# A change to a kernel

A Trainium2 kernel in Tile for eight cores. Each change is traced through the code before it is run; then its result is given, and at the end why.

## The inputs

From the reference program:

~~~python
kernel_name = 'mk_sandwich_d1_jaxref_r4_6669b2'
~~~

The reference program's inputs, by name, type and shape, before any split over the cores:

~~~text
L0_attn_x: bfloat16 [8, 512, 256]
L0_attn_w_q: bfloat16 [256, 1024]
L0_attn_w_kv: bfloat16 [256, 2048]
L0_attn_w_out: bfloat16 [1024, 256]
L0_attn_b_out: bfloat16 [256]
L0_attn_scale: bfloat16 [1, 16, 1, 1]
L0_ffn_w1_w: bfloat16 [1024, 256]
L0_ffn_w1_s: bfloat16 [1024]
L0_ffn_w2_w: bfloat16 [1024, 256]
L0_ffn_w2_s: bfloat16 [1024]
L0_ffn_h1_w: bfloat16 [1024, 1024]
L0_ffn_h1_s: bfloat16 [1024]
L0_ffn_h2_w: bfloat16 [1024, 1024]
L0_ffn_h2_s: bfloat16 [1024]
L0_ffn_w3_w: bfloat16 [256, 1024]
L0_ffn_w3_s: bfloat16 [256]
~~~

## The kernel

This version passes the check below.

~~~python
import concourse.bass as bass
from concourse import mybir
from concourse.masks import make_identity
AF = mybir.ActivationFunctionType
ALU = mybir.AluOpType
BF = mybir.dt.bfloat16
F32 = mybir.dt.float32
SHARD = ("core_a", "core_b", "hbm")
ALL = [list(range(8))]
PSUM = bass.MemoryType.PSUM
ENG = mybir.EngineType
def input_shard_spec():
    return {
        "L0_attn_x": (SHARD, None, None),
        "L0_ffn_w1_w": (SHARD, None),
        "L0_ffn_w2_w": (SHARD, None),
        "L0_ffn_h1_w": (SHARD, None),
        "L0_ffn_h2_w": (SHARD, None),
        "L0_ffn_w3_w": (None, SHARD),
    }
def kernel(tc, ins, outs):
    nc = tc.nc
    I = {k.replace("L0_", ""): v[tuple(slice(None) for _ in v.shape)] for k, v in ins.items()}
    out = outs[0]
    from contextlib import ExitStack
    with ExitStack() as ctx:
        cst = ctx.enter_context(tc.tile_pool(name="cst", bufs=1))
        x_sb = cst.tile([128, 4, 256], BF, name="x_sb")
        x_d = I["attn_x"][0].rearrange("(t p) d -> p t d", p=128)
        nc.sync.dma_start(out=x_sb[:, 0:2, :], in_=x_d[:, 0:2, :])
        nc.scalar.dma_start(out=x_sb[:, 2:4, :], in_=x_d[:, 2:4, :])
        wq = cst.tile([128, 2, 1024], BF, name="wq")
        wk = cst.tile([128, 2, 1024], BF, name="wk")
        wv = cst.tile([128, 2, 1024], BF, name="wv")
        wq_d = I["attn_w_q"].rearrange("(k p) n -> p k n", p=128)
        wkv_d = I["attn_w_kv"].rearrange("(k p) n -> p k n", p=128)
        nc.sync.dma_start(out=wq[:, :, 0:512], in_=wq_d[:, :, 0:512])
        nc.scalar.dma_start(out=wk[:, :, 0:512], in_=wkv_d[:, :, 0:512])
        nc.sync.dma_start(out=wv[:, :, 0:512], in_=wkv_d[:, :, 1024:1536])
        nc.sync.dma_start(out=wq[:, :, 512:1024], in_=wq_d[:, :, 512:1024])
        nc.sync.dma_start(out=wk[:, :, 512:1024], in_=wkv_d[:, :, 512:1024])
        nc.sync.dma_start(out=wv[:, :, 512:1024], in_=wkv_d[:, :, 1536:2048])
        raw12 = cst.tile([128, 512], BF, name="raw12")
        rawh1 = cst.tile([128, 1024], BF, name="rawh1")
        rawh2 = cst.tile([128, 1024], BF, name="rawh2")
        raw3 = cst.tile([128, 2, 128], BF, name="raw3")
        nc.sync.dma_start(out=raw12[:, 0:256], in_=I["ffn_w1_w"])
        nc.sync.dma_start(out=raw12[:, 256:512], in_=I["ffn_w2_w"])
        nc.sync.dma_start(out=rawh1[:], in_=I["ffn_h1_w"])
        nc.sync.dma_start(out=rawh2[:], in_=I["ffn_h2_w"])
        nc.sync.dma_start(out=raw3[:], in_=I["ffn_w3_w"].rearrange("(a p) i -> p a i", p=128))
        wo = cst.tile([128, 8, 256], BF, name="wo")
        nc.sync.dma_start(out=wo[:], in_=I["attn_w_out"].rearrange("(k p) n -> p k n", p=128))
        ident = cst.tile([128, 128], BF, name="ident")
        make_identity(nc, ident[:])
        scl = cst.tile([128, 16], BF, name="scl")
        nc.gpsimd.dma_start(out=scl[:], in_=I["attn_scale"].rearrange("a h b c -> (a b c) h").to_broadcast([128, 16]))
        srow = cst.tile([34, 128], BF, name="srow")
        for n, nm in enumerate(("w1_s", "w2_s", "h1_s", "h2_s")):
            nc.sync.dma_start(out=srow[n * 8:n * 8 + 8, :], in_=I["ffn_" + nm].rearrange("(a p) -> a p", p=128))
        nc.sync.dma_start(out=srow[32:34, :], in_=I["ffn_w3_s"].rearrange("(a p) -> a p", p=128))
        bo = cst.tile([128, 256], BF, name="bo")
        nc.gpsimd.memset(bo[:], 0.0)
        nc.sync.dma_start(out=bo[0:1, :], in_=I["attn_b_out"].rearrange("(a n) -> a n", a=1))
        warm = cst.tile([128, 512], BF, name="warm")
        nc.vector.memset(warm[:], 0.0)
        ones1 = cst.tile([128, 128], BF, name="ones1")
        nc.vector.memset(ones1[:], 1.0)
        sel2 = cst.tile([128, 2], BF, name="sel2")
        nc.vector.memset(sel2[:], 0.0)
        nc.vector.memset(sel2[0:64, 0:1], 1.0)
        nc.vector.memset(sel2[64:128, 1:2], 1.0)
        nhalf = cst.tile([128, 4], F32, name="nhalf")
        nc.vector.memset(nhalf[:], -0.5)
        rbs = [cst.tile([128, 4, 128], BF, name=f"rb{i}") for i in range(2)]
        for t in rbs:
            nc.gpsimd.memset(t[:], 0.0)
        V = cst.tile([128, 4, 16, 65], BF, name="V")
        nc.gpsimd.memset(V[:, :, :, 64:65], 1.0)
        selT = cst.tile([128, 4, 128], BF, name="selT")
        G1 = cst.tile([128, 8, 512], BF, name="G1")
        G2 = cst.tile([128, 8, 1024], BF, name="G2")
        G3 = cst.tile([128, 8, 1280], BF, name="G3")
        loc1 = cst.tile([128, 512], BF, name="loc1")
        loc2 = cst.tile([128, 1024], BF, name="loc2")
        loc3 = cst.tile([128, 1280], BF, name="loc3")
        ev = [cst.tile([128, 8, 256], BF, name=f"ev{t}") for t in range(4)]
        ev.append(cst.tile([64, 8, 256], BF, name="ev4"))
        scol = cst.tile([128, 34], F32, name="scol")
        hs1 = cst.tile([128, 8], F32, name="hs1")
        s12 = cst.tile([128, 8], F32, name="s12")
        qk = ctx.enter_context(tc.tile_pool(name="qk", bufs=1))
        wrk = ctx.enter_context(tc.tile_pool(name="wrk", bufs=2))
        sml = ctx.enter_context(tc.tile_pool(name="sml", bufs=4))
        ps = ctx.enter_context(tc.tile_pool(name="ps", bufs=2, space=PSUM))
        cc = ctx.enter_context(tc.collective(replica_groups=ALL, shared_outs=[G1[:], G2[:], G3[:]] + [e[:] for e in ev], sems=8))
        ctx.enter_context(tc.manual_schedule(engines={ENG.PE, ENG.Activation, ENG.DVE, ENG.Pool}))
        nc.scalar.preload_act_table_set("natural_log_exp_and_others")
        def pj(shape, dt, name):
            return ps.tile(shape, dt, name=name, tag="pj", bufs=3)
        def allgather(i, dst, src):
            cc.remote_dma_broadcast_einops(dst[:], src, remote_sem=cc.sems[i], repeat="R p f -> S p R f")
            cc.wait_inc(cc.sems[i], 16, acquire=[dst[:]])
        OT = [[qk.tile([128, 256], BF, name=f"OT{c}_{p}") for p in range(8)] for c in range(2)]
        wps = ps.tile([128, 512], F32, name="wps", tag="O", bufs=1)
        def warmup(n):
            for _ in range(n):
                nc.tensor.matmul(wps[:], lhsT=ones1[:], rhs=warm[:], start=True, stop=True)
        warmup(7)
        xnT = cst.tile([128, 2, 512], BF, name="xnT")
        raws, sqs, rTs, pts = {}, {}, {}, {}
        qh, kh = [None] * 8, [None] * 8
        def Amm(g, i, tag="pj", lo=0, n=512):
            pp, a = i // 2, i % 2
            w = wk if a else wq
            p = 2 * g + pp
            if (a, p) not in pts:
                pts[a, p] = ps.tile([128, 512], F32, name="pt", tag=tag, bufs=3 if tag == "pj" else 2)
            pt = pts[a, p]
            for k in range(2):
                nc.tensor.matmul(pt[:, lo:lo + n], lhsT=w[:, k, p * 128:(p + 1) * 128], rhs=xnT[:, k, lo:lo + n], start=(k == 0), stop=(k == 1))
        def Aev(g, i):
            pp, a = i // 2, i % 2
            p = 2 * g + pp
            pt = pts.pop((a, p))
            raw = wrk.tile([128, 512], BF, name="raw", bufs=8)
            if g >= 1 and i == 3:
                nc.vector.tensor_copy(out=raw[:], in_=pt[:])
            else:
                nc.scalar.copy(raw[:], pt[:])
            raws[a, p] = raw
            sq = wrk.tile([128, 512], BF, name="sq", bufs=5)
            eng = nc.gpsimd if g >= 1 and i in (0, 1) else nc.vector
            eng.tensor_tensor(out=sq[:], in0=raw[:], in1=raw[:], op=ALU.mult)
            sqs[a, p] = sq
        def A(g, i, tag="pj"):
            Amm(g, i, tag)
            Aev(g, i)
        mv = cst.tile([128, 4, 2], F32, name="mv")
        xn = cst.tile([128, 4, 256], BF, name="xn")
        for c in range(2):
            sts = [sml.tile([128, 6], F32, name="st") for _ in range(2)]
            for t in range(2):
                nc.vector.bn_stats(out=sts[t][:], in_=x_sb[:, 2 * c + t, :])
            for t in range(2):
                nc.vector.bn_aggr(out=mv[:, 2 * c + t, :], in_=sts[t][:])
            for t in (2 * c, 2 * c + 1):
                nc.vector.tensor_scalar(out=xn[:, t, :], in0=x_sb[:, t, :], scalar1=mv[:, t, 0:1], scalar2=None, op0=ALU.subtract)
            tp = pj([128, 2, 256], BF, "tpx")
            for t in range(2):
                for k in range(2):
                    nc.tensor.transpose(tp[:, k, t * 128:(t + 1) * 128], xn[:, 2 * c + t, k * 128:(k + 1) * 128], ident[:])
            nc.scalar.copy(xnT[:, :, c * 256:(c + 1) * 256], tp[:])
            if c == 0:
                Amm(0, 0, "S", 0, 256)
                Amm(0, 1, "S", 0, 256)
        var = cst.tile([128, 4, 1], F32, name="var")
        nc.vector.tensor_scalar(out=var[:], in0=mv[:, :, 1:2], scalar1=1e-5, scalar2=None, op0=ALU.add)
        irs2 = cst.tile([128, 4, 1], F32, name="irs2")
        nc.vector.reciprocal(out=irs2[:], in_=var[:])
        rs = cst.tile([128, 4, 1], F32, name="rs")
        nc.scalar.activation(rs[:], var[:], AF.Ln)
        nc.scalar.activation(rs[:], rs[:], AF.Exp, scale=-0.5)
        rsk = cst.tile([128, 4, 1], F32, name="rsk")
        nc.vector.tensor_scalar(out=rsk[:], in0=rs[:], scalar1=1024.0, scalar2=None, op0=ALU.mult)
        for b in range(4):
            nc.vector.tensor_copy(out=selT[:, b, :].rearrange("p (h d) -> p h d", d=64), in_=ident[:, 2 * b:2 * b + 2].unsqueeze(2).to_broadcast([128, 2, 64]))
        esc = cst.tile([128, 16], F32, name="esc")
        rse = cst.tile([128, 4, 16], F32, name="rse")
        def Bss(g):
            ss = pj([128, 4, 8], F32, "ss")
            for pp in range(2):
                for a in range(2):
                    c = a * 4 + pp * 2
                    for t in range(4):
                        nc.tensor.matmul(ss[:, t, c:c + 2], lhsT=sqs[a, 2 * g + pp][:, t * 128:(t + 1) * 128], rhs=sel2[:], start=True, stop=True)
            sm = sml.tile([128, 4, 8], F32, name="sm")
            nc.vector.tensor_tensor(out=sm[:], in0=ss[:], in1=irs2[:].to_broadcast([128, 4, 8]), op=ALU.mult)
            nc.vector.tensor_scalar(out=sm[:], in0=sm[:], scalar1=1e-24, scalar2=None, op0=ALU.max)
            sms[g] = sm
        sms = {}
        def Brs(g):
            sm = sms.pop(g)
            nc.scalar.activation(sm[:], sm[:], AF.Ln, scale=float(2 ** 20))
            r = sml.tile([128, 4, 8], F32, name="r")
            nc.scalar.activation(r[:], sm[:], AF.Exp, scale=-0.5)
            rb = rbs[g % 2]
            nc.vector.tensor_tensor(out=rb[:, :, 0:4], in0=r[:, :, 0:4], in1=rse[:, :, g * 4:(g + 1) * 4], op=ALU.mult)
            nc.vector.tensor_tensor(out=rb[:, :, 4:8], in0=r[:, :, 4:8], in1=rsk[:].to_broadcast([128, 4, 4]), op=ALU.mult)
        def Btr(g):
            rb = rbs[g % 2]
            tr = pj([128, 512], BF, "tr")
            for t in range(4):
                nc.tensor.transpose(tr[:, t * 128:(t + 1) * 128], rb[:, t, :], ident[:])
            rT = wrk.tile([128, 512], BF, name="rT", bufs=2)
            nc.vector.tensor_copy(out=rT[:], in_=tr[:])
            rTs[g] = rT
        def C(g, pp):
            for a, dst in ((0, qh), (1, kh)):
                p = 2 * g + pp
                bc = pj([128, 512], F32, "bc")
                nc.tensor.matmul(bc[:], lhsT=selT[:, a * 2 + pp, :], rhs=rTs[g][:], start=True, stop=True)
                d = qk.tile([128, 512], BF, name=f"h{a}_{p}")
                nc.vector.tensor_tensor(out=d[:], in0=bc[:], in1=raws[a, p][:], op=ALU.mult)
                dst[p] = d
        vts = {}
        def vmm(hh, t, tag="pj"):
            pt = ps.tile([128, 512], F32, name="pt", tag=tag, bufs=3 if tag == "pj" else 2)
            for k in range(2):
                nc.tensor.matmul(pt[:], lhsT=xnT[:, k, t * 128:(t + 1) * 128], rhs=wv[:, k, hh * 512:(hh + 1) * 512], start=(k == 0), stop=(k == 1))
            vts[hh, t] = pt
        def vev(hh, t):
            dst = V[:, t, hh * 8:(hh + 1) * 8, 0:64]
            src = vts.pop((hh, t))[:].rearrange("p (h d) -> p h d", d=64)
            if hh == 1 or t % 2 == 0:
                nc.vector.tensor_scalar(out=dst, in0=src, scalar1=rs[:, t, :], scalar2=None, op0=ALU.mult)
            else:
                nc.scalar.mul(dst, src, rs[:, t, :])
        def vproj(hh, t):
            vmm(hh, t)
            vev(hh, t)
        UN = [(0, 0), (0, 1), (1, 0), (0, 2), (0, 3), (1, 1), (0, 4), (0, 5), (1, 2), (0, 6), (0, 7), (1, 3), (1, 4), (1, 5), (1, 6), (1, 7)]
        PTs, osbs = {}, {}
        def S(n, jj):
            c, p = UN[n]
            if jj == 0:
                PTs[n] = wrk.tile([128, 2, 2, 2, 256], BF, name="PT", bufs=3)
            s = ps.tile([128, 2, 2, 256], F32, name="S", tag="S", bufs=2)
            for j in range(2):
                for hh in range(2):
                    sl = slice(hh * 64, hh * 64 + 64)
                    jt = jj * 2 + j
                    nc.tensor.matmul(s[:, hh, j, :], lhsT=kh[p][sl, jt * 128:(jt + 1) * 128], rhs=qh[p][sl, c * 256:(c + 1) * 256], start=True, stop=True)
            nc.scalar.activation(PTs[n][:, jj], s[:], AF.Exp)
        def AV(n, tag="O"):
            c, p = UN[n]
            PT = PTs.pop(n)
            osb = wrk.tile([128, 2, 128], BF, name="osb")
            O = ps.tile([128, 2, 2, 65], F32, name="O", tag=tag, bufs=1 if tag == "O" else 3)
            for hh in range(2):
                for t in range(2):
                    for j in range(4):
                        nc.tensor.matmul(O[:, hh, t, :], lhsT=PT[:, j // 2, hh, j % 2, t * 128:(t + 1) * 128], rhs=V[:, j, 2 * p + hh, :], start=(j == 0), stop=(j == 3))
            ri = sml.tile([128, 2, 2, 1], F32, name="ri")
            nc.vector.reciprocal(out=ri[:], in_=O[:, :, :, 64:65])
            nc.vector.tensor_tensor(out=osb[:].rearrange("p t (h d) -> p h t d", d=64), in0=O[:, :, :, 0:64], in1=ri[:].to_broadcast([128, 2, 2, 64]), op=ALU.mult)
            osbs[n] = osb
        def TO(n):
            c, p = UN[n]
            osb = osbs.pop(n)
            tp = pj([128, 256], BF, "tpo")
            for t in range(2):
                nc.tensor.transpose(tp[:, t * 128:(t + 1) * 128], osb[:, t, :], ident[:])
            nc.vector.tensor_copy(out=OT[c][p][:], in_=tp[:])
        def tblocks(dst, blocks):
            tw = pj([128, 1024], BF, "tw")
            n = len(blocks)
            for b, src in enumerate(blocks):
                nc.tensor.transpose(tw[:, b * 128:(b + 1) * 128], src, ident[:])
            nc.vector.tensor_copy(out=dst, in_=tw[:, 0:n * 128])
        def scales():
            ts = pj([128, 34], BF, "ts")
            nc.tensor.transpose(ts[:], srow[:], ident[0:34, 0:34])
            nc.vector.tensor_copy(out=scol[:], in_=ts[:])
            nc.vector.tensor_scalar(out=hs1[:], in0=scol[:, 0:8], scalar1=0.5, scalar2=None, op0=ALU.mult)
            nc.vector.tensor_tensor(out=s12[:], in0=hs1[:], in1=scol[:, 8:16], op=ALU.mult)
            for a in range(2):
                nc.vector.tensor_scalar(out=raw3[:, a, :], in0=raw3[:, a, :], scalar1=scol[:, 32 + a:33 + a], scalar2=None, op0=ALU.mult)
        def W(i):
            if i == 0:
                tblocks(loc1[:], [raw12[:, b * 128:(b + 1) * 128] for b in range(4)])
                allgather(0, G1, loc1[:])
            elif i == 1 or i == 2:
                o = (i - 1) * 512
                tblocks(loc2[:, o:o + 512], [rawh1[:, o + b * 128:o + (b + 1) * 128] for b in range(4)])
                if i == 2:
                    allgather(1, G2, loc2[:])
            elif i == 3:
                tblocks(loc3[:, 0:512], [rawh2[:, b * 128:(b + 1) * 128] for b in range(4)])
            elif i == 4:
                tblocks(loc3[:, 512:1024], [rawh2[:, b * 128:(b + 1) * 128] for b in range(4, 8)])
                tblocks(loc3[:, 1024:1280], [raw3[:, a, :] for a in range(2)])
                allgather(2, G3, loc3[:])
        x2 = cst.tile([128, 4, 256], F32, name="x2")
        xb = cst.tile([128, 4, 256], F32, name="xb")
        xn2T = cst.tile([128, 2, 512], BF, name="xn2T")
        def stats2(srcs, n=2):
            m = sml.tile([128, n, 2], F32, name=f"m{n}")
            sts = [sml.tile([128, 6], F32, name="st") for _ in range(n)]
            for i in range(n):
                nc.vector.bn_stats(out=sts[i][:], in_=srcs[i])
            for i in range(n):
                nc.vector.bn_aggr(out=m[:, i, :], in_=sts[i][:])
            r = sml.tile([128, n, 1], F32, name=f"rst{n}")
            nc.vector.tensor_scalar(out=r[:], in0=m[:, :, 1:2], scalar1=1e-5, scalar2=None, op0=ALU.add)
            nc.gpsimd.tensor_tensor(out=r[:], in0=r[:], in1=nhalf[:, 0:n].unsqueeze(2), op=ALU.pow)
            return m, r
        ys, L = {}, {}
        def OP(c, t):
            if t == 0:
                ys[c] = pj([128, 2, 256], F32, "y")
            y = ys[c]
            for p in range(8):
                nc.tensor.matmul(y[:, t, :], lhsT=OT[c][p][:, t * 128:(t + 1) * 128], rhs=wo[:, p, :], start=(p == 0), stop=False)
            nc.tensor.matmul(y[:, t, :], lhsT=ones1[:], rhs=bo[:], start=False, stop=True)
        def LN(c, step):
            y = ys[c]
            T = 2 * c
            if step == 0:
                L[c] = stats2([y[:, 0, :], y[:, 1, :]])
            elif step == 1:
                m, r = L[c]
                for t in range(2):
                    nc.vector.scalar_tensor_tensor(out=x2[:, T + t, :], in0=y[:, t, :], scalar=r[:, t, :], in1=x_sb[:, T + t, :], op0=ALU.mult, op1=ALU.add)
                mr = sml.tile([128, 2, 1], F32, name="mr")
                nc.vector.tensor_tensor(out=mr[:], in0=m[:, :, 0:1], in1=r[:], op=ALU.mult)
                m2, r2 = stats2([x2[:, T, :], x2[:, T + 1, :]])
                L[c] = (mr, m2, r2)
            elif step == 2:
                mr, m2, r2 = L[c]
                nb = sml.tile([128, 2, 1], F32, name="nb")
                nc.vector.scalar_tensor_tensor(out=nb[:], in0=m2[:, :, 0:1], scalar=-1.0, in1=r2[:], op0=ALU.mult, op1=ALU.mult)
                xn2 = wrk.tile([128, 2, 256], BF, name="xn2")
                if c == 1:
                    nc.scalar.activation(xn2[:, 0, :], x2[:, T, :], AF.Identity, scale=r2[:, 0, :], bias=nb[:, 0, :])
                for t in range(c, 2):
                    nc.vector.tensor_scalar(out=xn2[:, t, :], in0=x2[:, T + t, :], scalar1=r2[:, t, :], scalar2=nb[:, t, :], op0=ALU.mult, op1=ALU.add)
                for t in range(2):
                    nc.gpsimd.tensor_tensor(out=xb[:, T + t, :], in0=x2[:, T + t, :], in1=mr[:, t, :].to_broadcast([128, 256]), op=ALU.subtract)
                L[c] = xn2
            else:
                xn2 = L[c]
                tp = pj([128, 2, 256], BF, "tp2")
                for t in range(2):
                    for k in range(2):
                        nc.tensor.transpose(tp[:, k, t * 128:(t + 1) * 128], xn2[:, t, k * 128:(k + 1) * 128], ident[:])
                nc.scalar.copy(xn2T[:, :, c * 256:(c + 1) * 256], tp[:])
        h = [[[cst.tile([128, 256], BF, name=f"h{l}_{c}_{m}") for m in range(8)] for c in range(2)] for l in range(2)]
        h.append(h[0])
        def w12(c, m):
            cs = slice(c * 256, (c + 1) * 256)
            if m % 2 == 0:
                z = ps.tile([128, 2, 256], F32, name="zz", tag="S", bufs=2)
            else:
                z = pj([128, 2, 256], F32, "zz")
            z1, z2 = z[:, 0, :], z[:, 1, :]
            for k in range(2):
                nc.tensor.matmul(z1, lhsT=G1[:, m, k * 128:(k + 1) * 128], rhs=xn2T[:, k, cs], start=(k == 0), stop=(k == 1))
            for k in range(2):
                nc.tensor.matmul(z2, lhsT=G1[:, m, 256 + k * 128:256 + (k + 1) * 128], rhs=xn2T[:, k, cs], start=(k == 0), stop=(k == 1))
            th = wrk.tile([128, 256], F32, name="th", bufs=3)
            nc.scalar.activation(th[:], z1, AF.Tanh, scale=hs1[:, m:m + 1])
            if m % 2 == 0:
                u = wrk.tile([128, 256], F32, name="u", bufs=3)
                nc.vector.scalar_tensor_tensor(out=u[:], in0=th[:], scalar=1.0, in1=z1, op0=ALU.add, op1=ALU.mult)
                nc.vector.scalar_tensor_tensor(out=h[0][c][m][:], in0=z2, scalar=s12[:, m:m + 1], in1=u[:], op0=ALU.mult, op1=ALU.mult)
            else:
                z2s = wrk.tile([128, 256], BF, name="z2s", bufs=2)
                nc.scalar.mul(z2s[:], z2, s12[:, m:m + 1])
                ub = wrk.tile([128, 256], BF, name="ub", bufs=2)
                nc.vector.scalar_tensor_tensor(out=ub[:], in0=th[:], scalar=1.0, in1=z1, op0=ALU.add, op1=ALU.mult)
                nc.vector.tensor_tensor(out=h[0][c][m][:], in0=z2s[:], in1=ub[:], op=ALU.mult)
        def hid(l, c, ms, lo=0, n=256):
            G = G2 if l == 1 else G3
            ms = list(ms)
            zs = {}
            def mm(m, ks):
                if m not in zs:
                    zs[m] = pj([128, n], F32, "z")
                for k in ks:
                    nc.tensor.matmul(zs[m][:], lhsT=G[:, m, k * 128:(k + 1) * 128], rhs=h[l - 1][c][k][:, lo:lo + n], start=(k == 0), stop=(k == 7))
            for m in ms:
                if m == 0 and len(ms) > 1:
                    mm(0, range(7))
                    mm(1, range(7))
                    mm(0, [7])
                elif m == 1 and 0 in ms:
                    mm(1, [7])
                else:
                    mm(m, range(8))
                col = 8 + l * 8 + m
                nc.scalar.activation(h[l][c][m][:, lo:lo + n], zs[m][:], AF.Gelu, scale=scol[:, col:col + 1])
        fin = cst.tile([128, 4, 256], BF, name="fin")
        yy = {}
        TILES = [(0, 128), (128, 128), (256, 128), (384, 64), (448, 64)]
        def w3(i):
            lo, n = TILES[i]
            t, o = lo // 128, lo % 128
            yy[i] = ps.tile([128, 256], F32, name="y3", tag="S", bufs=2)
            for k in range(8):
                nc.tensor.matmul(yy[i][o:o + n, :], lhsT=h[2][t // 2][k][:, lo % 256:lo % 256 + n], rhs=G3[:, k, 1024:1280], start=(k == 0), stop=(k == 7))
        def fin_ln(i):
            lo, n = TILES[i]
            t, o = lo // 128, lo % 128
            P = slice(o, o + n)
            y = yy[i][P, :]
            st = sml.tile([128, 6], F32, name="st")
            nc.vector.bn_stats(out=st[P], in_=y)
            m = sml.tile([128, 2], F32, name="m1")
            nc.vector.bn_aggr(out=m[P], in_=st[P])
            r = sml.tile([128, 1], F32, name="rst1")
            nc.vector.tensor_scalar(out=r[P], in0=m[P, 1:2], scalar1=1e-5, scalar2=None, op0=ALU.add)
            nc.gpsimd.tensor_tensor(out=r[P], in0=r[P], in1=nhalf[P, 0:1], op=ALU.pow)
            tmp = wrk.tile([128, 256], F32, name="tmp")
            nc.vector.tensor_scalar(out=tmp[P], in0=y, scalar1=m[P, 0:1], scalar2=None, op0=ALU.subtract)
            nc.vector.scalar_tensor_tensor(out=fin[P, t, :], in0=tmp[P], scalar=r[P], in1=xb[P, t, :], op0=ALU.mult, op1=ALU.add)
            e = ev[i][0:n]
            cc.remote_dma_broadcast_einops(e, fin[P, t, :], remote_sem=cc.sems[3 + i], repeat="R p f -> S p R f")
            cc.wait_inc(cc.sems[3 + i], 16, acquire=[e])
            nc.sync.dma_start(out=out[:, lo:lo + n, :].rearrange("r p d -> p r d"), in_=e)
        Amm(0, 0, "S", 256, 256)
        Aev(0, 0)
        Amm(0, 1, "S", 256, 256)
        Aev(0, 1)
        A(0, 2)
        A(0, 3)
        vmm(0, 0, "S")
        vmm(0, 1, "S")
        nc.scalar.activation(esc[:], scl[:], AF.Exp)
        nc.vector.tensor_tensor(out=rse[:], in0=rsk[:].to_broadcast([128, 4, 16]), in1=esc[:].unsqueeze(1).to_broadcast([128, 4, 16]), op=ALU.mult)
        Bss(0)
        Brs(0)
        A(1, 0)
        A(1, 1)
        Btr(0)
        Amm(1, 2)
        C(0, 0)
        vev(0, 1)
        vev(0, 0)
        Aev(1, 2)
        fill = {
            0: [lambda: C(0, 1), lambda: vproj(0, 2)],
            1: [lambda: vproj(0, 3), lambda: A(1, 3)],
            2: [lambda: Bss(1), lambda: Brs(1)],
            3: [lambda: A(2, 0)],
            4: [lambda: Btr(1), lambda: vproj(1, 0)],
            5: [lambda: C(1, 0), lambda: A(2, 1)],
            6: [lambda: C(1, 1), lambda: A(2, 2)],
            7: [lambda: A(2, 3), lambda: vproj(1, 1)],
            8: [lambda: Bss(2), lambda: Brs(2)],
            9: [lambda: A(3, 0)],
            10: [lambda: Btr(2), lambda: vproj(1, 2)],
            11: [lambda: C(2, 0), lambda: A(3, 1)],
            12: [lambda: C(2, 1), lambda: A(3, 2)],
            13: [lambda: A(3, 3), lambda: vproj(1, 3)],
            14: [lambda: Bss(3), lambda: Brs(3)],
            15: [lambda: nc.scalar.preload_act_table_set("exp_and_others"), scales],
            16: [lambda: Btr(3)],
            17: [lambda: C(3, 0)],
            18: [lambda: C(3, 1)],
            19: [lambda: W(0)],
            20: [lambda: W(1)],
            21: [lambda: W(2)],
            22: [lambda: W(3)],
            23: [lambda: W(4)],
            24: [lambda: TO(10), lambda: OP(0, 0)],
            25: [lambda: OP(0, 1)],
            26: [lambda: LN(0, 0)],
            28: [lambda: LN(0, 1)],
            30: [lambda: LN(0, 2)],
            31: [lambda: LN(0, 3)],
        }
        for n in range(16):
            S(n, 0)
            if n < 0:
                S(n, 1)
            for f in fill.get(2 * n, ()):
                f()
            if n >= 0:
                S(n, 1)
            if n >= 2 and n != 12:
                TO(n - 2)
            if n >= 1:
                AV(n - 1)
            for f in fill.get(2 * n + 1, ()):
                f()
        AV(15, "pj")
        TO(14)
        w12(0, 0)
        w12(0, 1)
        TO(15)
        w12(0, 2)
        w12(0, 3)
        w12(0, 4)
        nc.scalar.preload_act_table_set("gelu_and_others")
        OP(1, 0)
        w12(0, 5)
        w12(0, 6)
        w12(0, 7)
        OP(1, 1)
        LN(1, 0)
        LN(1, 1)
        hid(1, 0, range(0, 3))
        LN(1, 2)
        hid(1, 0, range(3, 6))
        LN(1, 3)
        hid(1, 0, range(6, 8))
        w12(1, 0)
        for m in range(1, 8):
            w12(1, m)
            hid(2, 0, [m - 1])
        hid(2, 0, [7])
        hid(1, 1, [0, 1], 0, 128)
        w3(0)
        w3(1)
        fin_ln(0)
        fin_ln(1)
        hid(1, 1, range(2, 8), 0, 128)
        hid(2, 1, range(8), 0, 128)
        hid(1, 1, [0, 1], 128, 128)
        w3(2)
        fin_ln(2)
        hid(1, 1, range(2, 8), 128, 128)
        hid(2, 1, range(8), 128, 64)
        hid(2, 1, [0, 1], 192, 64)
        w3(3)
        fin_ln(3)
        hid(2, 1, range(2, 8), 192, 64)
        w3(4)
        fin_ln(4)
~~~

## The check

Each version is built for the chip and then run in the instruction-level simulator with its race detector on. The run must end, and the outputs must be finite and agree with the reference within bounds. A version can fail by a data race, a semaphore race, a deadlock, NaN or inf, wrong values, a read of memory that it has not written, or a refusal by the build. The simulator fills memory that was never written with NaN and refuses most reads of bytes that still belong to an earlier tile. Tile gives a tile its slot at its first write; tiles of one tag take their slots in the order in which the code first writes them, while other ready work may be reordered; a deadlock over slots is found when the kernel is built.

## Change 1, to the kernel above

~~~diff
--- before.py
+++ after.py
@@ -70,8 +70,6 @@
         nc.vector.memset(sel2[:], 0.0)
         nc.vector.memset(sel2[0:64, 0:1], 1.0)
         nc.vector.memset(sel2[64:128, 1:2], 1.0)
-        nhalf = cst.tile([128, 4], F32, name="nhalf")
-        nc.vector.memset(nhalf[:], -0.5)
         rbs = [cst.tile([128, 4, 128], BF, name=f"rb{i}") for i in range(2)]
         for t in rbs:
             nc.gpsimd.memset(t[:], 0.0)
@@ -212,7 +210,7 @@
         def vev(hh, t):
             dst = V[:, t, hh * 8:(hh + 1) * 8, 0:64]
             src = vts.pop((hh, t))[:].rearrange("p (h d) -> p h d", d=64)
-            if hh == 1 or t % 2 == 0:
+            if hh == 1 or t == 2:
                 nc.vector.tensor_scalar(out=dst, in0=src, scalar1=rs[:, t, :], scalar2=None, op0=ALU.mult)
             else:
                 nc.scalar.mul(dst, src, rs[:, t, :])
@@ -292,8 +290,7 @@
             for i in range(n):
                 nc.vector.bn_aggr(out=m[:, i, :], in_=sts[i][:])
             r = sml.tile([128, n, 1], F32, name=f"rst{n}")
-            nc.vector.tensor_scalar(out=r[:], in0=m[:, :, 1:2], scalar1=1e-5, scalar2=None, op0=ALU.add)
-            nc.gpsimd.tensor_tensor(out=r[:], in0=r[:], in1=nhalf[:, 0:n].unsqueeze(2), op=ALU.pow)
+            nc.gpsimd.tensor_scalar(out=r[:], in0=m[:, :, 1:2], scalar1=1e-5, scalar2=-0.5, op0=ALU.add, op1=ALU.pow)
             return m, r
         ys, L = {}, {}
         def OP(c, t):
@@ -399,8 +396,7 @@
             m = sml.tile([128, 2], F32, name="m1")
             nc.vector.bn_aggr(out=m[P], in_=st[P])
             r = sml.tile([128, 1], F32, name="rst1")
-            nc.vector.tensor_scalar(out=r[P], in0=m[P, 1:2], scalar1=1e-5, scalar2=None, op0=ALU.add)
-            nc.gpsimd.tensor_tensor(out=r[P], in0=r[P], in1=nhalf[P, 0:1], op=ALU.pow)
+            nc.gpsimd.tensor_scalar(out=r[P], in0=m[P, 1:2], scalar1=1e-5, scalar2=-0.5, op0=ALU.add, op1=ALU.pow)
             tmp = wrk.tile([128, 256], F32, name="tmp")
             nc.vector.tensor_scalar(out=tmp[P], in0=y, scalar1=m[P, 0:1], scalar2=None, op0=ALU.subtract)
             nc.vector.scalar_tensor_tensor(out=fin[P, t, :], in0=tmp[P], scalar=r[P], in1=xb[P, t, :], op0=ALU.mult, op1=ALU.add)
@@ -420,34 +416,33 @@
         nc.vector.tensor_tensor(out=rse[:], in0=rsk[:].to_broadcast([128, 4, 16]), in1=esc[:].unsqueeze(1).to_broadcast([128, 4, 16]), op=ALU.mult)
         Bss(0)
         Brs(0)
+        vev(0, 0)
         A(1, 0)
+        vev(0, 1)
         A(1, 1)
         Btr(0)
         Amm(1, 2)
         C(0, 0)
-        vev(0, 1)
-        vev(0, 0)
         Aev(1, 2)
         fill = {
-            0: [lambda: C(0, 1), lambda: vproj(0, 2)],
-            1: [lambda: vproj(0, 3), lambda: A(1, 3)],
-            2: [lambda: Bss(1), lambda: Brs(1)],
-            3: [lambda: A(2, 0)],
-            4: [lambda: Btr(1), lambda: vproj(1, 0)],
-            5: [lambda: C(1, 0), lambda: A(2, 1)],
-            6: [lambda: C(1, 1), lambda: A(2, 2)],
-            7: [lambda: A(2, 3), lambda: vproj(1, 1)],
-            8: [lambda: Bss(2), lambda: Brs(2)],
-            9: [lambda: A(3, 0)],
-            10: [lambda: Btr(2), lambda: vproj(1, 2)],
-            11: [lambda: C(2, 0), lambda: A(3, 1)],
-            12: [lambda: C(2, 1), lambda: A(3, 2)],
-            13: [lambda: A(3, 3), lambda: vproj(1, 3)],
-            14: [lambda: Bss(3), lambda: Brs(3)],
-            15: [lambda: nc.scalar.preload_act_table_set("exp_and_others"), scales],
-            16: [lambda: Btr(3)],
-            17: [lambda: C(3, 0)],
-            18: [lambda: C(3, 1)],
+            0: [lambda: C(0, 1), lambda: A(1, 3), lambda: vproj(0, 2)],
+            1: [lambda: vproj(0, 3), lambda: Bss(1), lambda: Brs(1)],
+            2: [lambda: A(2, 0)],
+            3: [lambda: Btr(1), lambda: vproj(1, 0)],
+            4: [lambda: C(1, 0), lambda: A(2, 1)],
+            5: [lambda: C(1, 1), lambda: A(2, 2)],
+            6: [lambda: A(2, 3)],
+            7: [lambda: Bss(2), lambda: Brs(2), lambda: vproj(1, 1)],
+            8: [lambda: A(3, 0)],
+            9: [lambda: Btr(2), lambda: vproj(1, 2)],
+            10: [lambda: C(2, 0), lambda: A(3, 1)],
+            11: [lambda: C(2, 1), lambda: A(3, 2)],
+            12: [lambda: A(3, 3)],
+            13: [lambda: Bss(3), lambda: Brs(3), lambda: vproj(1, 3)],
+            14: [lambda: nc.scalar.preload_act_table_set("exp_and_others"), scales],
+            15: [lambda: Btr(3)],
+            16: [lambda: C(3, 0)],
+            17: [lambda: C(3, 1)],
             19: [lambda: W(0)],
             20: [lambda: W(1)],
             21: [lambda: W(2)],
~~~

### Trace

1. The hunks in diff order.
   - Hunk 1 drops the `cst` tile `nhalf` [128,4] F32 and its DVE memset.
   - Hunk 2 changes `vev`: the test `hh == 1 or t % 2 == 0` becomes `hh == 1 or t == 2`, so only (0,0) moves from DVE to ACT. It touches `V[:, 0, 0:8, 0:64]`.
   - Hunk 3 (`stats2`) fuses the DVE add and the Pool pow into one Pool `tensor_scalar` from `m` to `r`.
   - Hunk 4 (`fin_ln`) does the same on slice `P`.
   - Hunk 5 puts `vev(0, 0)` and `vev(0, 1)` around `A(1, 0)`, and moves most of `fill` 0..18 earlier. It touches tags pj (3), S (2), raw (8), sq (5), rT (2), `rbs` (2), `V`, `qh`/`kh` and the ACT table loads.

2. Does any reader of `nhalf` remain? Its only uses were `in1=nhalf[:, 0:n].unsqueeze(2)` and `in1=nhalf[P, 0:1]`. Both lines are deleted in hunks 3 and 4. No dangling name is left.

3. `vev(0, 0)` now runs `nc.scalar.mul(dst, src, rs[:, t, :])` with t=0. The source is a PSUM F32 tile, the destination is SBUF bf16, and the scale is a [128,1] F32 operand. The Trainium skill lets ScalarE read PSUM and take a per-partition pointer scale. `rs` is written by `nc.scalar.activation(rs[:], rs[:], AF.Exp, scale=-0.5)`, well before. Tile derives the read-after-write wait from that access. The memset of column 64:65 of `V` is disjoint from 0:64. This closes.

4. The new Pool instruction is `nc.gpsimd.tensor_scalar(out=r[:], in0=m[:, :, 1:2], scalar1=1e-5, scalar2=-0.5, op0=ALU.add, op1=ALU.pow)`.
   - Memory: does it touch PSUM? `m` and `r` come from `sml`, an SBUF pool; `bn_stats` on DVE reads `y` in PSUM. The ban on Pool touching PSUM is respected.
   - Shapes: out and in0 are both [128,n,1]; in `fin_ln` both are [n,1] at the same start partition, 64 for i=4.
   - Operation: the result is (var+1e-5)^-0.5, the same arithmetic as the old pair. The pow op already ran on Pool as a tensor_tensor. The Trainium skill does not say which tensor_scalar ops Pool accepts, so a small residual risk of refusal stays.
   - Written bytes: `bn_aggr(out=m[:, i, :], ...)` fills both columns for each i, and `m[P]` is filled by `bn_aggr(out=m[P], ...)`. Every byte read has been written.

5. Ordering of `r` in `stats2`: the writer is now Pool alone and the readers are DVE (`scalar=r[:, t, :]`) and, for `r2`, ACT. These are cross-engine edges that Tile semaphores. `m` gains a Pool reader, which Tile includes in its release. Pool to Pool: the next Pool users of `mr` read a DVE product, not `r` directly. No unordered pair appears.

6. The S tag has two slots. `vmm(0, 0, "S")` and `vmm(0, 1, "S")` hold both, and `S(0, 0)` needs one. The releases are `vev(0, 0)` and `vev(0, 1)`, now before `A(1, 1)`, hence earlier than `S(0, 0)`. On ACT the order is Ln, Exp of `Brs(0)`, mul (0,0), raw copy, mul (0,1), raw copy. Each depends only on earlier code. No cycle.

7. The pj tag has three slots. Could `Amm(1, 2)` held across `C(0, 0)` jam it? The sequence is tr, pt(1,2), bc, bc. The tr slot is freed by the `rT` copy inside `Btr(0)`, and the preceding pts by their raw copies. At the second bc the live tiles are pt, bc and bc, which is three. pt is then released by `Aev(1, 2)` on ACT. In fill 0, `C(0,1)`, `A(1,3)` and `vproj(0,2)` each free their own tiles. No other hold crosses an allocation in the moved region; `y` begins at fill 24, unmoved.

8. sq has five slots. Group 1 sqs come from `A(1,0)`, `A(1,1)`, `Aev(1,2)` and `A(1,3)` in fill 0. `Bss(1)` in fill 1 follows all four, so `sqs[a, 2 * g + pp]` exists. Group 1's second sq is the sixth and reuses the first, read by `Bss(0)`. Group 2 sqs are written in fills 2, 4, 5 and 6, before `Bss(2)` in 7. Group 3 in 8, 10, 11 and 12, before `Bss(3)` in 13. At most four are pending plus one spare.

9. raw has eight slots. Groups 0 and 1 fill all eight. The ninth, `A(2,0)` in fill 2, reuses the tile read by `C(0,0)`. The tenth in fill 4 reuses (1,0), also read by `C(0,0)`; the eleventh and twelfth need `C(0,1)` from fill 0. The thirteenth, `A(3,0)` in fill 8, needs `C(1,0)` in fill 4. The fifteenth in fill 11 needs `C(1,1)` in fill 5. Every release precedes its reuse in code.

10. `rbs` and rT. `Brs(1)` fill 1, `Btr(1)` fill 3. `Brs(2)` fill 7 rewrites rb0 after `Btr(0)`; `Btr(2)` fill 9. `Brs(3)` fill 13 rewrites rb1 after `Btr(1)`; `Btr(3)` fill 15. rT for g=2 replaces g=0's, last read by `C(0,1)`; g=3 replaces g=1's, last read in fill 5. Columns 8..127 of rb stay zero from the memset.

11. Are `qh`/`kh` ready? The lists hold None until `C` runs.
   - p=1: fill 0, used by `S(1, 0)`.
   - p=2: fill 4 (n=2), used at n=3. p=3: fill 5, used at n=4.
   - p=4: fill 10 (n=5), used at n=6. p=5: fill 11, used at n=7.
   - p=6: fill 16 (n=8), used at n=9. p=7: fill 17, used at n=10.
   All are in time.

12. `V` before `AV`. `AV(0)` is traced at n=1, after `vproj(0,3)` in fill 1 (end of n=0). Heads 8..15 are first read by `AV(6)` (p=4) in n=7. The last writer is `vproj(1,3)` in fill 13, at the end of n=6. The margin is one step, and it closes.

13. Activation tables. The last Ln is `Brs(3)` in fill 13; `preload_act_table_set("exp_and_others")` is now in fill 14. Exp continues in either set, and the Trainium skill places tanh in exp_and_others. ACT order is fixed by the manual schedule, so no Ln lands after the switch.

14. `scales` in fill 14 reads `srow` rows 0..33, all loaded by the five DMAs, and rescales `raw3` long before `W(4)` in fill 23. Its pj tile is released at once by the `scol` copy. `fill.get(18, ())` tolerates the missing key. The collective semaphores and W calls keep their place.

15. Weighing: no step yields a fault. The riskiest new access is the Pool read of `m` with add then pow, closed for data by `bn_aggr(out=m[:, i, :], ...)` and for memory by the SBUF pool `sml`; a refusal of that instruction form is the main residue. The schedule shift keeps each release and producer ahead of its reuse. The forecast is a pass.

Verdict before the run: it passes the check (chance of passing: 91 in 100).

### Result

The version was refused by the build.

~~~text
AssertionError: tensor_scalar on nc.gpsimd: op0=add and op1=pow must each be one of bypass, add, subtract, mult, max, min, is_equal, is_gt, is_ge, is_le, is_lt, the Pool engine's TENSOR_SCALAR op set (neuron-cc: NCC_IXCG966 "Instruction engine check failed (Pool)"; a bit-vector op pair is a Vector-engine-only form there, NCC_IBIR766). not_equal and the bit-vector ops run on nc.vector.tensor_scalar; divide, pow, mod and abs_max on neither engine's tensor_scalar
~~~

## Trying a fix

The message refuses `tensor_scalar` on `nc.gpsimd` with `op0=add` and `op1=pow`: `pow` is outside the Pool engine's TENSOR_SCALAR set and, it adds, on neither engine's `tensor_scalar`. `add` is in the set. Step 4 left the instruction form open as a residual risk. The change wrote the form twice, in `stats2` and in `fin_ln`; tracing meets it first in `stats2`, called by `LN(0, 0)` in fill 26. Moving the line to `nc.vector` cannot help. A repair must supply the exponent as a tensor, since Pool `tensor_tensor` with `op=ALU.pow` built in the passing kernel. So `nhalf`, its memset to -0.5 and the add and pow pair return at both places. The new `vev` test and the new schedule play no part in the refusal and stay.

~~~diff
--- before.py
+++ after.py
@@ -71,4 +71,6 @@
         nc.vector.memset(sel2[0:64, 0:1], 1.0)
         nc.vector.memset(sel2[64:128, 1:2], 1.0)
+        nhalf = cst.tile([128, 4], F32, name="nhalf")
+        nc.vector.memset(nhalf[:], -0.5)
         rbs = [cst.tile([128, 4, 128], BF, name=f"rb{i}") for i in range(2)]
         for t in rbs:
@@ -291,5 +293,6 @@
                 nc.vector.bn_aggr(out=m[:, i, :], in_=sts[i][:])
             r = sml.tile([128, n, 1], F32, name=f"rst{n}")
-            nc.gpsimd.tensor_scalar(out=r[:], in0=m[:, :, 1:2], scalar1=1e-5, scalar2=-0.5, op0=ALU.add, op1=ALU.pow)
+            nc.vector.tensor_scalar(out=r[:], in0=m[:, :, 1:2], scalar1=1e-5, scalar2=None, op0=ALU.add)
+            nc.gpsimd.tensor_tensor(out=r[:], in0=r[:], in1=nhalf[:, 0:n].unsqueeze(2), op=ALU.pow)
             return m, r
         ys, L = {}, {}
@@ -397,5 +400,6 @@
             nc.vector.bn_aggr(out=m[P], in_=st[P])
             r = sml.tile([128, 1], F32, name="rst1")
-            nc.gpsimd.tensor_scalar(out=r[P], in0=m[P, 1:2], scalar1=1e-5, scalar2=-0.5, op0=ALU.add, op1=ALU.pow)
+            nc.vector.tensor_scalar(out=r[P], in0=m[P, 1:2], scalar1=1e-5, scalar2=None, op0=ALU.add)
+            nc.gpsimd.tensor_tensor(out=r[P], in0=r[P], in1=nhalf[P, 0:1], op=ALU.pow)
             tmp = wrk.tile([128, 256], F32, name="tmp")
             nc.vector.tensor_scalar(out=tmp[P], in0=y, scalar1=m[P, 0:1], scalar2=None, op0=ALU.subtract)
~~~

No `tensor_scalar` with `pow` remains, and the restored pairs are those of the passing kernel, with `nhalf` taking back its 32 bytes per partition. What is untried is the moved schedule, which the refusal may have hidden. Recounted, `pj` peaks at its three slots around `C(0, 0)`, `sq` has four waiting tiles in five slots, and each `C` precedes its `S`. A slot deadlock is the main remaining risk, and a small one, so a pass is expected. Chance of passing: 93 in 100.

The patched version passed the check.

The pass confirms that the refused form was the only fault the check finds, and that the moved schedule and the new `vev` test stand; it took both fused lines out together, so no run shows either alone, and the patched version was not run on a chip. The exponent need not be supplied as a tensor in every repair, as the text before the run says: the kernel forms `rs` with `AF.Ln` and `AF.Exp` on ACT. The restored pair is one repair of several, and it is the one known to build. The patch cures the fault. It gives up the removal of `nhalf` and both fused instructions, so the add is back on DVE.

## Why change 1 failed

The rule that decides the case comes from the message: the ops of a `tensor_scalar` are checked against the set of that instruction on its engine, not against what the engine runs in other instructions. Before the change the exponent came from `nhalf`, as the second tensor of a Pool `tensor_tensor`, and `nc.vector.tensor_scalar` did the add alone, so no `tensor_scalar` carried the power.

On a chip. The build refuses this version, so no program exists and nothing reaches a chip.

The trace in hindsight. Step 4 went wrong. It noted that "The pow op already ran on Pool as a tensor_tensor" and left the new `tensor_scalar` form as "a small residual risk of refusal". An op accepted in one instruction on an engine need not be accepted in another.

The printed code gave a sign: the passing kernel kept a whole constant tile, `nhalf`, and split each computation over two engines, although a two-op `tensor_scalar` with immediates would be shorter. `nc.vector.tensor_scalar` already takes two ops in `xn2`, so the split was not for want of a two-op form. Step 15 named the right instruction as the riskiest, closed its data and memory, and kept the refusal as a residue; its forecast of a pass was wrong.

Step 5 argues about the fused write of `r`, which the patched version takes out, so no run tested it. Steps 6 to 14, on slots, order and activation tables, concern code that stands unchanged in the patched version, which passed; steps 8 and 11 hold when recounted.

To carry over. When a change moves an op into another instruction or to another engine, as a fusion into one `tensor_scalar` does, check each op against that instruction's own op set on that engine; `pow` working in a Pool `tensor_tensor` does not make it legal as either op of a `tensor_scalar`, on Pool or on Vector.
